# Scheduling of the per-pair mixture-weight loads and the block-load wait in the sync engine's main loop

A Trainium2 kernel in raw Bass, reviewed for correctness before it was run.

## The reference

~~~python
import numpy as np
import jax
import jax.numpy as jnp
def _softmax(x, axis=-1):
    return jax.nn.softmax(x, axis=axis)
def _gelu(x):
    return jax.nn.gelu(x, approximate=True)
def _silu(x):
    return jax.nn.silu(x)
def _sigmoid(x):
    return jax.nn.sigmoid(x)
def _layernorm(x, axis=-1, eps=1e-05):
    m = jnp.mean(x, axis=axis, keepdims=True)
    v = jnp.var(x, axis=axis, keepdims=True)
    return (x - m) / jnp.sqrt(v + eps)
def _scatter_add(tgt, idx, src, axis=0):
    return tgt.at[idx].add(src)
def _segment_sum(src, seg, n):
    return jax.ops.segment_sum(src, seg, n)
kernel_name = 'mk_adaln_ffn_d2_seqx_r4_91ae7b'
def setup_inputs(seed: int=0):
    np.random.seed(seed)
    _w = jnp.asarray
    def _rec_inputs():
        import jax
        import jax.numpy as jnp
        _rk = jax.random.key(seed)
        x = -0.000125 + 0.9999 * jax.random.normal(jax.random.fold_in(_rk, 1), (32, 64, 1024), jnp.float32)
        _lenS = 64 - jax.random.randint(jax.random.fold_in(_rk, 7), (32,), 0, max(1, 64 // 4) + 1, jnp.int32)
        _lenS2 = 64 - jax.random.randint(jax.random.fold_in(_rk, 8), (32,), 0, max(1, 64 // 4) + 1, jnp.int32)
        cond_128 = 0.0061147 + 1.02565 * jax.random.normal(jax.random.fold_in(_rk, 11), (32, 128), jnp.float32)
        fside_S_0 = -0.022604 + 0.987366 * jax.random.normal(jax.random.fold_in(_rk, 12), (64,), jnp.float32)
        return (x, cond_128, fside_S_0)
    x, cond_128, fside_S_0 = _rec_inputs()
    def _L0_cond_setup():
        import jax, jax.numpy as jnp
        import numpy as np
        from jax import lax
        N, C_IN, L = (32, 64, 1024)
        C_OUT, K, GROUPS = (64, 9, 4)
        C_DIM, PAD, STRIDE = (128, 4, 1)
        key = jax.random.key(seed)
        k1, k2, k3, k4, k5 = jax.random.split(key, 5)
        x = jax.random.normal(k1, (N, C_IN, L), dtype=jnp.float32)
        c = jax.random.normal(k2, (N, C_DIM), dtype=jnp.float32)
        weight = jax.random.normal(k3, (C_OUT, C_IN // GROUPS, K), dtype=jnp.float32)
        c_weight = jax.random.normal(k4, (C_OUT, C_DIM), dtype=jnp.float32)
        bias = jax.random.normal(k5, (C_OUT,), dtype=jnp.float32)
        return {'x': x, 'c': c, 'weight': weight, 'c_weight': c_weight, 'bias': bias}
    _L0_cond_all = _L0_cond_setup()
    _L0_cond_in = {k: v for k, v in _L0_cond_all.items() if k in ('weight', 'c_weight')}
    del _L0_cond_all
    def _L0_ffn_setup():
        import jax, jax.numpy as jnp
        import numpy as np
        RANKS = (8, 16, 32, 64)
        TOPK = 1
        SCALING = 1.0 / 4
        key = jax.random.key(seed)
        ks = jax.random.split(key, 7)
        D_IN, D_OUT, MAX_R, N_RANKS = (1024, 1024, 64, len(RANKS))
        B_, S_ = (4, 512)
        return {'hidden_states': jax.random.normal(ks[0], (B_, S_, D_IN), jnp.float32), 'W': jax.random.normal(ks[1], (D_OUT, D_IN), jnp.float32) * 0.02, 'b': jax.random.normal(ks[2], (D_OUT,), jnp.float32) * 0.02, 'A': jax.random.normal(ks[3], (MAX_R, D_IN), jnp.float32) * 0.02, 'B': jnp.zeros((D_OUT, MAX_R), jnp.float32) + jax.random.normal(ks[4], (D_OUT, MAX_R), jnp.float32) * 0.02, 'gate_w': jax.random.normal(ks[5], (N_RANKS, D_IN), jnp.float32) * 0.02, 'gate_b': jax.random.normal(ks[6], (N_RANKS,), jnp.float32) * 0.02}
    _L0_ffn_all = _L0_ffn_setup()
    _L0_ffn_in = {k: v for k, v in _L0_ffn_all.items() if k in ('W', 'b', 'A', 'B', 'gate_w', 'gate_b')}
    del _L0_ffn_all
    def _L1_cond_setup():
        import jax, jax.numpy as jnp
        import numpy as np
        K = 8
        T = 1.0
        D_EMBD = 128
        IN_C = 64
        OUT_C = 64
        BS = 32
        H = 1024
        HID = 128
        key = jax.random.key(seed)
        ks = jax.random.split(key, 10)
        s = lambda fan_in: 1.0 / np.sqrt(fan_in)
        return {'x': jax.random.normal(ks[0], (BS, IN_C, H), dtype=jnp.float32), 'embedding': jax.random.normal(ks[1], (BS, D_EMBD), dtype=jnp.float32), 'W0': jax.random.normal(ks[2], (D_EMBD, HID), dtype=jnp.float32) * s(D_EMBD), 'b0': jnp.zeros((HID,), dtype=jnp.float32), 'W1': jax.random.normal(ks[3], (HID, HID), dtype=jnp.float32) * s(HID), 'b1': jnp.zeros((HID,), dtype=jnp.float32), 'W2': jax.random.normal(ks[4], (HID, K), dtype=jnp.float32) * s(HID), 'b2': jnp.zeros((K,), dtype=jnp.float32), 'weight': jax.random.normal(ks[5], (K, OUT_C, IN_C, 1), dtype=jnp.float32) * s(IN_C), 'bias_k': jax.random.normal(ks[6], (K, OUT_C), dtype=jnp.float32) * 0.1}
    _L1_cond_all = _L1_cond_setup()
    _L1_cond_in = {k: v for k, v in _L1_cond_all.items() if k in ('W0', 'b0', 'W1', 'b1', 'W2', 'b2', 'weight', 'bias_k')}
    del _L1_cond_all
    def _L1_ffn_setup():
        import jax, jax.numpy as jnp
        import numpy as np
        def sparsemax(z):
            E = z.shape[-1]
            z_sorted = -jnp.sort(-z, axis=-1)
            z_cum = jnp.cumsum(z_sorted, axis=-1)
            k = jnp.arange(1, E + 1, dtype=z.dtype)
            support = 1.0 + k * z_sorted > z_cum
            k_z = jnp.sum(support, axis=-1, keepdims=True)
            tau_sum = jnp.take_along_axis(z_cum, k_z.astype(jnp.int32) - 1, axis=-1)
            tau = (tau_sum - 1.0) / k_z.astype(z.dtype)
            return jnp.maximum(z - tau, 0.0)
        key = jax.random.key(seed)
        ks = jax.random.split(key, 6)
        B, S, D_IN, D_OUT, E, R = (8, 512, 1024, 1024, 8, 16)
        x = jax.random.normal(ks[0], (B, S, D_IN), dtype=jnp.float32)
        W_base = jax.random.normal(ks[1], (D_OUT, D_IN), dtype=jnp.float32) * D_IN ** (-0.5)
        b_base = jax.random.normal(ks[2], (D_OUT,), dtype=jnp.float32) * 0.01
        W_router = jax.random.normal(ks[3], (E, D_IN), dtype=jnp.float32) * D_IN ** (-0.5)
        b_router = jnp.zeros((E,), dtype=jnp.float32)
        lora_A = jax.random.normal(ks[4], (E, D_IN, R), dtype=jnp.float32) * D_IN ** (-0.5)
        lora_B = jnp.zeros((E, R, D_OUT), dtype=jnp.float32)
        return {'x': x, 'W_base': W_base, 'b_base': b_base, 'W_router': W_router, 'b_router': b_router, 'lora_A': lora_A, 'lora_B': lora_B}
    _L1_ffn_all = _L1_ffn_setup()
    _L1_ffn_in = {k: v for k, v in _L1_ffn_all.items() if k in ('W_base', 'b_base', 'W_router', 'b_router', 'lora_A', 'lora_B')}
    del _L1_ffn_all
    return {'x': x, 'cond_128': cond_128, 'fside_S_0': fside_S_0, 'L0_cond_weight': _L0_cond_in['weight'], 'L0_cond_c_weight': _L0_cond_in['c_weight'], 'L0_ffn_W': _L0_ffn_in['W'], 'L0_ffn_b': _L0_ffn_in['b'], 'L0_ffn_A': _L0_ffn_in['A'], 'L0_ffn_B': _L0_ffn_in['B'], 'L0_ffn_gate_w': _L0_ffn_in['gate_w'], 'L0_ffn_gate_b': _L0_ffn_in['gate_b'], 'L1_cond_W0': _L1_cond_in['W0'], 'L1_cond_b0': _L1_cond_in['b0'], 'L1_cond_W1': _L1_cond_in['W1'], 'L1_cond_b1': _L1_cond_in['b1'], 'L1_cond_W2': _L1_cond_in['W2'], 'L1_cond_b2': _L1_cond_in['b2'], 'L1_cond_weight': _L1_cond_in['weight'], 'L1_cond_bias_k': _L1_cond_in['bias_k'], 'L1_ffn_W_base': _L1_ffn_in['W_base'], 'L1_ffn_b_base': _L1_ffn_in['b_base'], 'L1_ffn_W_router': _L1_ffn_in['W_router'], 'L1_ffn_b_router': _L1_ffn_in['b_router'], 'L1_ffn_lora_A': _L1_ffn_in['lora_A'], 'L1_ffn_lora_B': _L1_ffn_in['lora_B']}
def reference(x, cond_128, fside_S_0, L0_cond_weight, L0_cond_c_weight, L0_ffn_W, L0_ffn_b, L0_ffn_A, L0_ffn_B, L0_ffn_gate_w, L0_ffn_gate_b, L1_cond_W0, L1_cond_b0, L1_cond_W1, L1_cond_b1, L1_cond_W2, L1_cond_b2, L1_cond_weight, L1_cond_bias_k, L1_ffn_W_base, L1_ffn_b_base, L1_ffn_W_router, L1_ffn_b_router, L1_ffn_lora_A, L1_ffn_lora_B):
    import jax
    import jax.numpy as jnp
    def _L0_cond_ref(x, c, weight, c_weight, bias):
        import jax, jax.numpy as jnp
        import numpy as np
        from jax import lax
        N, C_IN, L = (32, 64, 1024)
        C_OUT, K, GROUPS = (64, 9, 4)
        C_DIM, PAD, STRIDE = (128, 4, 1)
        out = lax.conv_general_dilated(x, weight, window_strides=(STRIDE,), padding=[(PAD, PAD)], dimension_numbers=('NCH', 'OIH', 'NCH'), feature_group_count=GROUPS)
        ctx = jnp.einsum('nd,od->no', c, c_weight)
        out = out + ctx[:, :, None] + bias[None, :, None]
        return out
    def _L0_ffn_ref(hidden_states, W, b, A, B, gate_w, gate_b):
        import jax, jax.numpy as jnp
        import numpy as np
        RANKS = (8, 16, 32, 64)
        TOPK = 1
        SCALING = 1.0 / 4
        bsz, seq, d_in = hidden_states.shape
        out = jnp.einsum('bsd,od->bso', hidden_states, W) + b
        x = hidden_states.reshape(-1, d_in)
        scores = x @ gate_w.T + gate_b
        probs = jax.nn.softmax(scores, axis=-1)
        routing_weights, selected = jax.lax.top_k(probs, TOPK)
        routing_weights = routing_weights / jnp.sum(routing_weights, axis=-1, keepdims=True)
        lora_outputs = jnp.stack([x @ A[:r, :].T @ B[:, :r].T for r in RANKS], axis=1)
        sel = jnp.take_along_axis(lora_outputs, selected[:, :, None], axis=1)
        final = jnp.sum(sel * routing_weights[:, :, None], axis=1)
        return out + final.reshape(bsz, seq, -1)
    def _L1_cond_ref(x, embedding, W0, b0, W1, b1, W2, b2, weight, bias_k):
        import jax, jax.numpy as jnp
        import numpy as np
        K = 8
        T = 1.0
        D_EMBD = 128
        IN_C = 64
        OUT_C = 64
        BS = 32
        H = 1024
        HID = 128
        h = jax.nn.gelu(embedding @ W0 + b0, approximate=False)
        h = jax.nn.gelu(h @ W1 + b1, approximate=False)
        att = jax.nn.softmax((h @ W2 + b2) / T, axis=-1)
        agg_w = jnp.einsum('bk,koi->boi', att, weight[..., 0])
        agg_b = att @ bias_k
        out = jnp.einsum('boi,bih->boh', agg_w, x) + agg_b[:, :, None]
        return out
    def _L1_ffn_ref(x, W_base, b_base, W_router, b_router, lora_A, lora_B):
        import jax, jax.numpy as jnp
        import numpy as np
        def sparsemax(z):
            E = z.shape[-1]
            z_sorted = -jnp.sort(-z, axis=-1)
            z_cum = jnp.cumsum(z_sorted, axis=-1)
            k = jnp.arange(1, E + 1, dtype=z.dtype)
            support = 1.0 + k * z_sorted > z_cum
            k_z = jnp.sum(support, axis=-1, keepdims=True)
            tau_sum = jnp.take_along_axis(z_cum, k_z.astype(jnp.int32) - 1, axis=-1)
            tau = (tau_sum - 1.0) / k_z.astype(z.dtype)
            return jnp.maximum(z - tau, 0.0)
        base_out = jnp.einsum('bsd,od->bso', x, W_base) + b_base
        logits = jnp.einsum('bsd,ed->bse', x, W_router) + b_router
        weights = sparsemax(logits)
        h = jnp.einsum('bsd,edr->bser', x, lora_A)
        expert_out = jnp.einsum('bser,bse,ero->bso', h, weights, lora_B)
        return base_out + expert_out
    x = x + _L0_ffn_ref(_L0_cond_ref(x, cond_128, L0_cond_weight, L0_cond_c_weight, fside_S_0), L0_ffn_W, L0_ffn_b, L0_ffn_A, L0_ffn_B, L0_ffn_gate_w, L0_ffn_gate_b)
    x = x + _L1_ffn_ref(_L1_cond_ref(x, cond_128, L1_cond_W0, L1_cond_b0, L1_cond_W1, L1_cond_b1, L1_cond_W2, L1_cond_b2, L1_cond_weight, L1_cond_bias_k), L1_ffn_W_base, L1_ffn_b_base, L1_ffn_W_router, L1_ffn_b_router, L1_ffn_lora_A, L1_ffn_lora_B)
    return x
_drawn_inputs = setup_inputs
def setup_inputs(seed=0):
    import zlib
    import numpy as np
    out = dict(_drawn_inputs(seed))
    spreads = {'L1_cond_b0': (0.0, 0.473),
     'L1_cond_b1': (0.0, 0.334),
     'L1_cond_b2': (0.0, 0.276),
     'L1_ffn_b_router': (0.0, 0.8),
     'L1_ffn_lora_B': (0.0, 0.1)}
    factors = {'L0_ffn_b': 28.623, 'L0_ffn_gate_b': 40.536, 'L1_cond_bias_k': 8.0, 'L1_ffn_b_base': 64.0}
    for name, (base, spread) in spreads.items():
        noise = np.random.default_rng([zlib.crc32(name.encode()), seed]).standard_normal(out[name].shape)
        drawn = base * np.exp(spread * noise) if base else spread * noise
        out[name] = jnp.asarray(drawn.astype(out[name].dtype))
    for name, factor in factors.items():
        out[name] = (out[name] * factor).astype(out[name].dtype)
    return out
~~~

## The kernel before

This version failed with a data race:

~~~text
RaceCondition: Single-core race (core 0)
WRITE(agg) without proper synchronization with prior op WRITE(agg) that updates agg_loaded to 16, but this WRITE only waited on agg_loaded >= 0. Both are SDMA packets (numbered per (queue, engine) ring, over the whole run, in the order their producers registered them): prior is packets on HWDGE queue of SP (qSPDynamicHW) engines 0,1,2,3,4,5,6,7,8,9,10,11,12,13,14,15 (#98 on engine 0); current is packets on HWDGE queue of SP (qSPDynamicHW) engines 0,1,2,3,4,5,6,7,8,9,10,11,12,13,14,15 (#100 on engine 0): same ring (engine 0), but no packet from #98 up to (not including) #100 carries DMB or WB,  [cut]
Prior Instruction I-236 :  SP DMACopy out=[dt.float32@agg_set:[[256, 128], [128, 2], [1, 128]]] in=[dt.float32@agg_scratch_set:[[128, 128], [16384, 2], [1, 128]]] queue=qSPDynamicHW mode=Copy oob_is_err=True cce_op=AluOpType.bypass single_packet=False ant_dge_precooked=True  update:S[agg_loaded]+=16
Current Instruction I-240 :  SP DMACopy wait:S[agg_stored]>=16 out=[dt.float32@agg_set:[[256, 128], [128, 2], [1, 128]]] in=[dt.float32@agg_scratch_set:[[128, 128], [16384, 2], [1, 128]]] queue=qSPDynamicHW mode=Copy oob_is_err=True cce_op=AluOpType.bypass single_packet=False ant_dge_precooked=True  update:S[agg_loaded]+=16
~~~

Parts that the change does not touch are left out, as marked.

~~~python
from contextlib import ExitStack
import numpy as np
import concourse.bass as bass
from concourse import mybir
F32 = mybir.dt.float32
F32R = mybir.dt.float32r
ALU = mybir.AluOpType
ACT = mybir.ActivationFunctionType
AX_X = mybir.AxisListType.X
P = 128
NB, CH, D = 32, 64, 1024
TILES = NB * CH // P
PAIRS = TILES // 2
NCH = D // P
HK = NCH // 2
BANK = 512
GROUPS, TAPS, PAD = 4, 9, 4
GC = CH // GROUPS
POS = P // GC
QB = D // POS
QX = QB + 1
TOEP = 2 * POS + POS - 1
RANK = 64
RANKS = (8, 16, 32, 64)
HID0 = RANK + len(RANKS)
BIAS_HI, BIAS_LO = 64, 96
ROWS0 = BIAS_LO + 1
EXP, ER = 8, 16
HID1 = EXP * ER + EXP
W0COLS, W1COLS = D + HID0, D + HID1
HALF = (432, 464)
PLAIN = (W0COLS - 2 * HALF[0], W1COLS - 2 * HALF[1])
REST = (D - 2 * HALF[0], D - 2 * HALF[1])
HMAX, PMAX = max(HALF), max(PLAIN)
# ... lines 35 to 38 left out
SLOTS = 7
P1, P2, P3, P4, P5, P6, P7 = range(7)
KMIX = 8
OQ = P // (2 * KMIX)
MIXES = CH // OQ
EMB = 128
WARM, WARM_WEIGHTS = 7, 6
PK_C = 0
PK_CW = PK_C + NB
# ... lines 48 to 51 left out
PACK = PK_B0 + 2
RW_FS = 0
RW_GB = RW_FS + CH
RW_B2 = RW_GB + len(RANKS)
RW_RB = RW_B2 + KMIX
ROW = RW_RB + EXP
PREP_JOBS = ((), ((0, B11), (2, B21)), ((3, B22), (0, T1)), ((1, T3), (3, T2)), ((2, T4),))
PREP_BASE = 5 * HK
PREP_STEPS = PREP_BASE + 7
PREP_FIRST, PREP_LAST = 1, 6
PREP_A_PAIR = 5
STAGES = 4
# ... lines 64 to 67 left out
def layer(g):
    return g // PAIRS
def build(nc, x, xblk, toep, wcat0, bcat0, bias0, wcat1, bcat1, b_base, pack, rows, mixw, bias_k, out):
    x_t = x.rearrange("(t n) c h -> t (n c) h", n=2)
    out_t = out.rearrange("(t n) c h -> t (n c) h", n=2)
    def scratch(name, shape):
        return nc.dram_tensor(name, shape, F32, kind="Internal").ap()
# ... lines 75 to 81 left out
    with ExitStack() as ctx:
        def sb(name, shape, dt=F32):
            return ctx.enter_context(nc.sbuf_tensor(name, shape, dt))
        def bank(name):
            return ctx.enter_context(nc.psum_tensor(name, [P, BANK], F32))
        def sem(name):
            return ctx.enter_context(nc.semaphore(name))
# ... lines 89 to 130 left out
        with nc.sbuf_tensor("w_raw", [P, NCH, W0COLS], F32) as w_raw:
# ... lines 132 to 149 left out
        wp_loaded, lb_loaded = sem("wp_loaded"), sem("lb_loaded")
        ctx_stored, aggb_stored, agg_stored = sem("ctx_stored"), sem("aggb_stored"), sem("agg_stored")
        prep_raw = sem("prep_raw")
        prep_stored = [sem(f"prep_stored{i}") for i in range(STAGES)]
# ... lines 154 to 159 left out
        alo_done = [sem(f"alo_done{i}") for i in range(4)]
        s_sum = sem("s_sum")
        shi_done = [sem(f"shi_done{i}") for i in range(4)]
        slo_done = [sem(f"slo_done{i}") for i in range(4)]
        uthi_done, uthi_second, utlo_done = sem("uthi_done"), sem("uthi_second"), sem("utlo_done")
        prep_hi, prep_lo, prep_sum = sem("prep_hi"), sem("prep_lo"), sem("prep_sum")
        mix_done, sum_done = sem("mix_done"), sem("sum_done")
        dense0_done = sem("dense0_done")
        pl_done = sem("pl_done")
        p_done = [sem(f"p{i + 1}_done") for i in range(7)]
        c11_done, c12_done, c21_done, c22_done = sem("c11_done"), sem("c12_done"), sem("c21_done"), sem("c22_done")
        q_done = [sem("q0_done"), sem("q1_done")]
        took_p1, took_p5, took_u2, took_w = sem("took_p1"), sem("took_p5"), sem("took_u2"), sem("took_w")
        fin11, fin12, fin21, fin22 = sem("fin11"), sem("fin12"), sem("fin21"), sem("fin22")
        finq = [sem("finq0"), sem("finq1")]
        x_biased = [sem(f"x_biased{q}") for q in range(4)]
        gate_op, gate_max, exp_done = sem("gate_op"), sem("gate_max"), sem("exp_done")
        gated, ut_done = sem("gated"), sem("ut_done")
        consts = sem("consts")
        ctx_mm, ctx_sum = sem("ctx_mm"), sem("ctx_sum")
        mlp_mm, mlp_h = sem("mlp_mm"), sem("mlp_h")
        att_op, att_exp, att_t, att_copied = sem("att_op"), sem("att_exp"), sem("att_t"), sem("att_copied")
        att_diag_done = sem("att_diag_done")
        agg_mm, agg_zero, agg_read = sem("agg_mm"), sem("agg_zero"), sem("agg_read")
        aggb_mm, aggb_copied = sem("aggb_mm"), sem("aggb_copied")
        block = ctx.enter_context(nc.Block())
        LAST = 2 * PAIRS - 1
        GATE0, GATE1 = 7, 6
        N_CONSTS = 9 + EXP
        CONVS = 2 * TILES
        def hi(part):
            return part.bitcast(F32)
        def region(q, l):
            return q // 2, *((0, HALF[l]) if q % 2 == 0 else (HALF[l], D))
        def slot_b(part, i, l):
            return part[:, i, :, 0:HALF[l]]
        def raw_block(kc, i):
            h = HALF[0]
            return w_raw[:, kc + HK * (i // 2), h * (i % 2):h * (i % 2) + h]
        def prep_block(i):
            return praw[:, HMAX * i:HMAX * i + HMAX]
        def prep_job(step, n):
            if step < PREP_BASE:
                kc = step // 5
                i, slot = PREP_JOBS[step % 5][n]
                return HMAX * i, HMAX, wb_d[:, slot, :, kc, :]
            if step < PREP_BASE + 3:
                at = HMAX * (2 * (step - PREP_BASE - 1) + n)
                return at, HMAX, wp_d[:, :, at:at + HMAX]
            at = HMAX * (2 * (step - PREP_BASE - 4) + n)
            width = min(HMAX, D - at)
            return at, width, lb_d[:, :, at:at + width]
        def prep_sums_needed(step):
            done = min(step, PREP_BASE)
            return done // 5 * 4 + (0, 0, 1, 3, 4)[done % 5]
        def prep_loads(step):
            done = min(step // 5 + 1, HK) * 32
            return done + 16 * (step >= PREP_BASE) + 16 * (step >= PREP_BASE + 3)
        def a_free(eng, op, g):
            if g == 1:
                eng.wait_ge(dense0_done, 1 + op // 2)
            elif g > 1:
                if op == A11:
                    eng.wait_ge(p_done[P1], g - 1)
                if op == A12:
                    eng.wait_ge(p_done[P2], g - 1)
                if op == A21:
                    eng.wait_ge(pl_done, 2 * g)
                if op == A22:
                    eng.wait_ge(p_done[P4], g - 1)
        S_ORDER = (S1, S3, S2, S4)
        @block.sync
        def _(sp):
            def load_blocks(T):
                if T < TILES:
                    sp.dma_start(blk[T % 2][:, :], xblk[T]).then_inc(blk_loaded[T % 2], 16)
                elif T < 2 * TILES:
                    sp.dma_start(blk[T % 2][:, 0:D], x1_t[T - TILES]).then_inc(blk_loaded[T % 2], 16)
            def load_rows(g):
                if g <= LAST:
                    l = layer(g)
                    src = (ctx_d, aggb_d)[l].rearrange("(g n) c -> g (n c)", n=4)[g - PAIRS * l]
                    sp.dma_start(ctx_row[:, :, :].rearrange("p t c -> p (t c)"),
                                 src.partition_broadcast(P)).then_inc(ctx_loaded, 16)
            def load_agg(g):
                if PAIRS <= g <= LAST:
                    t = 2 * (g - PAIRS)
                    sp.dma_start(agg[:, :, :], agg_d[t:t + 2].rearrange("t p c -> p t c")).then_inc(agg_loaded, 16)
            def load_w(k):
                sp.dma_start(w_raw[:, k, :], wcat0[:, k, :]).then_inc(w_loaded[k], 16)
            def load_x(q, g):
                l = layer(g)
                s, a, b = region(q, l)
                sp.dma_start(xs[s][:, a:b], (x_t, x1_t)[l][2 * (g - PAIRS * l) + s][:, a:b]).then_inc(x_loaded[q], 16)
            def store_x(q, g):
                l = layer(g)
                s, a, b = region(q, l)
                sp.dma_start((x1_t, out_t)[l][2 * (g - PAIRS * l) + s][:, a:b], xs[s][:, a:b]).then_inc(x_stored[q], 16)
            def stored(q, g):
                sp.wait_ge(x_stored[q], 16 * (g + 1))
            sp.dma_start(pk[:, :], pack).then_inc(s_pk, 16)
            load_blocks(0)
            for g in range(GROUPS):
                src = bass.AP(toep.tensor, g * GC * TOEP * GC, [[TOEP * GC, GC], [GC, POS], [1, 2 * P]])
                sp.dma_start(filt[:, g, :], src).then_inc(s_filt[g], 16)
            for k in range(4):
                load_w(k)
            sp.wait_ge(ctx_sum, 1)
            sp.dma_start(ctx_d, ctx_sb[:, :]).then_inc(ctx_stored, 16)
            load_blocks(1)
            for k in range(4, NCH):
                load_w(k)
            sp.dma_start(bias_raw[BIAS_HI:ROWS0, :], bias0).then_inc(s_bias0, 16)
            sp.dma_start(xs[1][:, :], bcat0).then_inc(s_lb, 16)
            load_x(0, 0)
            load_x(1, 0)
            sp.wait_ge(mix_done, 2)
            load_blocks(2)
            sp.wait_ge(ctx_stored, 16)
            sp.wait_ge(sum_done, 4)
            load_rows(1)
            load_blocks(3)
            sp.wait_ge(bias_split, 1)
            sp.dma_start(mixw_sb[:, :, :], mixw).then_inc(s_mixw, 16)
            sp.wait_ge(lblo_done, 1)
            load_x(2, 0)
            load_x(3, 0)
            sp.wait_ge(aggb_copied, 1)
            sp.dma_start(aggb_d, aggb_sb[:, :]).then_inc(aggb_stored, 16)
            sp.wait_ge(fin11, 1)
            store_x(0, 0)
            sp.wait_ge(fin12, 1)
            sp.wait_ge(finq[0], 1)
            store_x(1, 0)
            sp.wait_ge(mix_done, 6)
            load_blocks(4)
            stored(0, 0)
            load_x(0, 1)
            stored(1, 0)
            load_x(1, 1)
            sp.wait_ge(fin21, 1)
            store_x(2, 0)
            sp.wait_ge(fin22, 1)
            sp.wait_ge(finq[1], 1)
            store_x(3, 0)
            sp.wait_ge(agg_read, 4)
            sp.dma_start(agg_d.rearrange("t p c -> p t c"),
                         praw[:, :].rearrange("p (t c) -> p t c", c=P)).then_inc(agg_stored, 16)
            sp.wait_ge(mix_done, 8)
            load_blocks(5)
            sp.wait_ge(sum_done, 8)
            load_rows(2)
            stored(2, 0)
            load_x(2, 1)
            stored(3, 0)
            load_x(3, 1)
            sp.wait_ge(aggb_stored, 16)
            for g in range(1, LAST + 1):
                if g > 1:
                    sp.wait_ge(fin22, g)
                    sp.wait_ge(finq[1], g)
                    store_x(3, g - 1)
                    sp.wait_ge(fin12, g)
                    store_x(1, g - 1)
                    stored(3, g - 1)
                    stored(1, g - 1)
                    if g == PAIRS:
                        for q in (0, 1, 3, 2):
                            load_x(q, g)
                    else:
                        load_x(3, g)
                        load_x(1, g)
                if g == PAIRS - 1:
                    sp.wait_ge(pl_done, 2 * PAIRS)
                    for part, half in ((wp_hi, 0), (wp_lo, 1)):
                        sp.dma_start(hi(part[:, :, :].rearrange("p k c -> p (k c)")), wp_d[half]).then_inc(wp_loaded, 16)
                    for i, product in ((B11, P1), (B21, P2)):
                        sp.wait_ge(p_done[product], g)
                        for part, half in ((wb_hi, 0), (wb_lo, 1)):
                            sp.dma_start(hi(part[:, i, :, :]), wb_d[half, i]).then_inc(slot_loaded[i], 16)
                sp.wait_ge(mix_done, 2 * (2 * g + 2) + 2) if g < LAST else None
                if g < LAST:
                    load_blocks(2 * g + 4)
                if g == PAIRS - 1:
                    for i, product in ((T4, P4), (T1, P5)):
                        sp.wait_ge(p_done[product], g)
                        for part, half in ((wb_hi, 0), (wb_lo, 1)):
                            sp.dma_start(hi(part[:, i, :, :]), wb_d[half, i]).then_inc(slot_loaded[i], 16)
                sp.wait_ge(fin11, g + 1)
                store_x(0, g)
                stored(0, g)
                if g < LAST and g + 1 != PAIRS:
                    load_x(0, g + 1)
                if g < LAST:
                    sp.wait_ge(mix_done, 2 * (2 * g + 3) + 2)
                    load_blocks(2 * g + 5)
                    load_agg(g + 2)
                    sp.wait_ge(sum_done, 2 * (2 * g + 3) + 2)
                    load_rows(g + 2)
                if g == PAIRS - 2:
                    sp.wait_ge(agg_stored, 16)
                    load_agg(PAIRS)
                if g == PAIRS - 1:
                    sp.dma_start(bbase, b_base.partition_broadcast(P)).then_inc(s_bbase, 16)
                    sp.wait_ge(p_done[P6], g)
                    for part, half in ((wb_hi, 0), (wb_lo, 1)):
                        sp.dma_start(hi(part[:, T2, :, :]), wb_d[half, T2]).then_inc(slot_loaded[T2], 16)
                sp.wait_ge(fin21, g + 1)
                store_x(2, g)
                stored(2, g)
                if g < LAST and g + 1 != PAIRS:
                    load_x(2, g + 1)
                if g == PAIRS - 1:
                    for i, product in ((T3, P7), (B22, P3)):
                        sp.wait_ge(p_done[product], g)
                        for part, half in ((wb_hi, 0), (wb_lo, 1)):
                            sp.dma_start(hi(part[:, i, :, :]), wb_d[half, i]).then_inc(slot_loaded[i], 16)
                    sp.wait_ge(c12_done, g + 1)
                    sp.wait_ge(c22_done, g + 1)
                    for part, half in ((lb_hi, 0), (lb_lo, 1)):
                        sp.dma_start(hi(part[:, :]), lb_d[half]).then_inc(lb_loaded, 16)
            sp.wait_ge(fin22, LAST + 1)
            sp.wait_ge(finq[1], LAST + 1)
            store_x(3, LAST)
            sp.wait_ge(fin12, LAST + 1)
            sp.wait_ge(finq[0], LAST + 1)
            store_x(1, LAST)
            for q in range(4):
                stored(q, LAST)
        @block.gpsimd
        def _(pool):
            pool.memset(ones[:, :], 1.0).then_inc(consts, 1)
            pool.memset(ident[:, :], 0.0).then_inc(consts, 1)
            pool.wait_ge(consts, 2)
            pool.affine_select(out=ident[:, :], in_=ident[:, :], compare_op=ALU.not_equal, fill=1.0, base=0,
                               pattern=[[-1, P]], channel_multiplier=1).then_inc(consts, 1)
            pool.affine_select(out=diag[:, :], in_=ones[:, 0:2 * OQ], compare_op=ALU.is_ge, fill=0.0, base=0,
                               pattern=[[-KMIX, 2 * OQ]], channel_multiplier=1).then_inc(consts, 1)
            pool.wait_ge(consts, 4)
            pool.affine_select(out=diag[:, :], in_=diag[:, :], compare_op=ALU.is_ge, fill=0.0, base=KMIX - 1,
                               pattern=[[KMIX, 2 * OQ]], channel_multiplier=-1).then_inc(consts, 1)
            for k in range(EXP):
                pool.memset(inv_k[:, k:k + 1], 1.0 / (k + 1)).then_inc(consts, 1)
            pool.memset(keep[:, 0:1], 1.0).then_inc(consts, 1)
            pool.wait_ge(consts, N_CONSTS - 3)
            pool.memset(hi(ut_lo[RANK:P, :, :]), 0.0).then_inc(consts, 1)
            pool.wait_ge(consts, N_CONSTS - 2)
            pool.memset(hi(ut_lo[BIAS_HI:BIAS_HI + 1, :, :]), 1.0).then_inc(consts, 1)
            pool.wait_ge(consts, N_CONSTS - 1)
            pool.memset(hi(ut_lo[BIAS_LO:BIAS_LO + 1, :, :]), 1.0).then_inc(consts, 1)
            pool.wait_ge(consts, N_CONSTS)
            pool.wait_ge(lbhi_done, 1)
            pool.tensor_tensor(lb_lo[BIAS_LO:ROWS0, :], bias_raw[BIAS_LO:ROWS0, :], hi(lb_lo[BIAS_LO:ROWS0, :]),
                               ALU.subtract).then_inc(bias_split, 1)
            pool.wait_ge(bias_split, 1)
            for kc in range(HK):
                pool.wait_ge(wlo_done, 2 * (kc + HK) + 1)
                pool.tensor_tensor(raw_block(kc, 0), raw_block(kc, 1), raw_block(kc, 0), ALU.subtract).then_inc(t_sum, 1)
                pool.tensor_tensor(raw_block(kc, 1), raw_block(kc, 3), raw_block(kc, 1), ALU.subtract).then_inc(t_sum, 1)
                pool.wait_ge(t_sum, 4 * kc + 2)
                pool.tensor_tensor(raw_block(kc, 3), raw_block(kc, 3), raw_block(kc, 0), ALU.subtract).then_inc(t_sum, 1)
                pool.wait_ge(t_sum, 4 * kc + 3)
                pool.tensor_tensor(raw_block(kc, 2), raw_block(kc, 2), raw_block(kc, 3), ALU.subtract).then_inc(t_sum, 1)
            for i in (T1, T2, T3, T4):
                pool.wait_ge(tlo_done[i], HK)
            pool.memset(praw[:, :], 0.0).then_inc(agg_zero, 1)
            def sums(g):
                n = 4 * (g - 1)
                pool.wait_ge(alo_done[A21], g + 1)
                pool.wait_ge(alo_done[A22], g + 1)
                pool.tensor_tensor(mixed[:, A22, :, :], mixed[:, A21, :, :], mixed[:, A22, :, :], ALU.add).then_inc(s_sum, 1)
                pool.wait_ge(alo_done[A11], g + 1)
                pool.wait_ge(s_sum, n + 1)
                pool.tensor_tensor(mixed[:, A21, :, :], mixed[:, A11, :, :], mixed[:, A21, :, :], ALU.subtract).then_inc(s_sum, 1)
                pool.wait_ge(s_sum, n + 2)
                pool.tensor_tensor(mixed[:, A11, :, :], mixed[:, A22, :, :], mixed[:, A11, :, :], ALU.subtract).then_inc(s_sum, 1)
                pool.wait_ge(alo_done[A12], g + 1)
                pool.wait_ge(s_sum, n + 3)
                pool.tensor_tensor(mixed[:, A12, :, :], mixed[:, A12, :, :], mixed[:, A11, :, :], ALU.subtract).then_inc(s_sum, 1)
            def prep(step):
                j = prep_jobs_before(step)
                jobs = prep_jobs_before(step + 1) - j
                for n in range(jobs):
                    at, width, _ = prep_job(step, n)
                    stage = (j + n) % STAGES
                    pool.wait_ge(prep_hi, j + n + 1)
                    pool.tensor_tensor(stg_lo[:, stage, 0:width], praw[:, at:at + width], hi(stg_hi[:, stage, 0:width]),
                                       ALU.subtract).then_inc(prep_lo, 1)
                if step >= PREP_BASE or jobs == 0:
                    return
                pool.wait_ge(prep_lo, j + jobs)
                n = step // 5 * 4
                if step % 5 == 1:
                    pool.tensor_tensor(prep_block(0), prep_block(1), prep_block(0), ALU.subtract).then_inc(prep_sum, 1)
                if step % 5 == 2:
                    pool.tensor_tensor(prep_block(1), prep_block(3), prep_block(1), ALU.subtract).then_inc(prep_sum, 1)
                    pool.wait_ge(prep_sum, n + 2)
                    pool.tensor_tensor(prep_block(3), prep_block(3), prep_block(0), ALU.subtract).then_inc(prep_sum, 1)
                if step % 5 == 3:
                    pool.wait_ge(prep_sum, n + 3)
                    pool.tensor_tensor(prep_block(2), prep_block(2), prep_block(3), ALU.subtract).then_inc(prep_sum, 1)
            def add_base(q, g):
                if PAIRS <= g <= LAST:
                    s, a, b = region(q, 1)
                    pool.wait_ge(x_loaded[q], 16 * (g + 1))
                    pool.tensor_tensor(xs[s][:, a:b], xs[s][:, a:b], bbase[:, a:b], ALU.add).then_inc(x_biased[q], 1)
            sums(1)
            for g in range(1, LAST + 1):
                if g == PAIRS:
                    pool.wait_ge(s_bbase, 16)
                    for q in (0, 1, 3, 2):
                        add_base(q, g)
                else:
                    add_base(2, g)
                    add_base(3, g)
                    add_base(1, g)
                if PREP_FIRST <= g <= PREP_LAST:
                    for step in range(PREP_A_PAIR * (g - PREP_FIRST), min(PREP_A_PAIR * (g - PREP_FIRST + 1), PREP_STEPS)):
                        prep(step)
                if g + 1 != PAIRS:
                    add_base(0, g + 1)
                if g < LAST:
                    sums(g + 1)
        @block.scalar
        def _(act):
            def split_w(k):
                i = (B11, B21)[k // HK]
                h = HALF[0]
                act.wait_ge(w_loaded[k], 16)
                act.copy(wb_hi[:, i:i + 2, k % HK, 0:h],
                         w_raw[:, k, 0:2 * h].rearrange("p (i c) -> p i c", i=2)).then_inc(whi_done, 1)
                act.copy(wp_hi[:, k, 0:PLAIN[0]], w_raw[:, k, 2 * h:]).then_inc(whi_done, 1)
            def split_t(i, block_, first=0):
                for kc in range(HK):
                    act.wait_ge(t_sum, 4 * kc + first)
                    act.copy(wb_hi[:, i, kc, 0:HALF[0]], raw_block(kc, block_)).then_inc(thi_done[i], 1)
            def gelu(m):
                act.wait_ge(mlp_mm, m + 1)
                act.activation(hg[:, m, :], b_u[:, NB * m:NB * m + NB], ACT.Gelu,
                               bias=pk[:, PK_B0 + m:PK_B0 + m + 1]).then_inc(mlp_h, 1)
            def split_a(op, g):
                T = 2 * g + op // 2
                if layer(g) == 0:
                    act.wait_ge(sum_done, 2 * T + 2)
                else:
                    act.wait_ge(sum_done, 2 * T + 1 + op % 2)
                a_free(act, op, g)
                act.copy(a_hi[:, op, :, :], mixed[:, op, :, :]).then_inc(ahi_done[op], 1)
            S_AT = {S1: A22, S2: A11, S3: A21, S4: A12}
            S_USER = {S1: P5, S2: P6, S3: P7, S4: P3}
            def split_s(i, g):
                act.wait_ge(s_sum, 4 * (g - 1) + S_ORDER.index(i) + 1)
                if g > 1:
                    act.wait_ge(p_done[S_USER[i]], g - 1)
                act.copy(s_hi[:, i, :, :], mixed[:, S_AT[i], :, :]).then_inc(shi_done[i], 1)
            def split_ut(T):
                s, g = T % 2, T // 2
                act.wait_ge(ut_done, T + 1)
                if g > 0:
                    act.wait_ge((c12_done, c22_done)[s], g)
                act.copy(ut_hi[:, s, :], b_u[:, P * s:P * s + P]).then_inc(uthi_done, 1)
                if T < TILES:
                    act.copy(ut_lo[0:RANK, s, :], b_u[0:RANK, P * s:P * s + P]).then_inc(uthi_second, 1)
            def gate_exp(T):
                if T < TILES:
                    act.wait_ge(gate_max, T + 1)
                    act.activation(ex[:, :], sc[:, 0:4], ACT.Exp, bias=st[:, 0:1],
                                   accum_out=st[:, 1:2]).then_inc(exp_done, 1)
            def prep_store(step):
                j = prep_jobs_before(step)
                for n in range(prep_jobs_before(step + 1) - j):
                    _, width, dst = prep_job(step, n)
                    stage = (j + n) % STAGES
                    act.wait_ge(prep_lo, j + n + 1)
                    act.dma_start(dst[0], hi(stg_hi[:, stage, 0:width])).then_inc(prep_stored[stage], 16)
                    act.dma_start(dst[1], hi(stg_lo[:, stage, 0:width])).then_inc(prep_stored[stage], 16)
            def prep(step):
                if step > PREP_STEPS:
                    return
                if step > 0:
                    prep_store(step - 1)
                if step == PREP_STEPS:
# ... lines 542 to 544 left out
                if jobs == 0:
                    act.wait_ge(agg_stored, 16)
                    if j:
                        act.wait_ge(prep_lo, j)
# ... lines 549 to 554 left out
                    elif step == PREP_BASE:
                        act.dma_start(praw[:, 0:NCH * PMAX].rearrange("p (k c) -> p k c", c=PMAX),
                                      wcat1[:, :, 2 * HMAX:]).then_inc(prep_raw, 16)
                    else:
                        act.dma_start(praw[:, 0:D], bcat1).then_inc(prep_raw, 16)
                for n in range(jobs):
# ... lines 561 to 640 left out
        def _(dve):
# ... lines 642 to 661 left out
            def sum_mix(T, n):
# ... lines 663 to 669 left out
                if g > 0:
                    dve.wait_ge(ctx_loaded, 16 * g)
                dve.wait_ge(mix_done, 2 * T + n + 1)
                src = mix_bank(T, n)
                if T < TILES:
                    row = ctx_row[:, s:s + 1, CH * n:CH * n + CH].to_broadcast([P, POS, CH])
                    dst = mixed[:, 2 * s:2 * s + 2, :, CH * n:CH * n + CH].rearrange("p q a c -> p (q a) c")
                    dve.tensor_tensor(dst, src[:, :].rearrange("p (a c) -> p a c", c=CH), row, ALU.add).then_inc(sum_done, 1)
                else:
                    row = ctx_row[:, s:s + 1, :].to_broadcast([P, HK, P])
                    dve.tensor_tensor(mixed[:, 2 * s + n, :, :], src[:, :].rearrange("p (a c) -> p a c", c=P), row,
# ... lines 681 to 685 left out
            S_AT = {S1: A22, S2: A11, S3: A21, S4: A12}
# ... lines 687 to 690 left out
            def split_ut(T):
# ... lines 692 to 694 left out
                if T < TILES:
                    dve.tensor_tensor(ut_hi[RANK:P, s, :], src[RANK:P, :], hi(ut_hi[RANK:P, s, :]),
                                      ALU.subtract).then_inc(utlo_done, 1)
                else:
                    dve.tensor_tensor(ut_lo[:, s, :], src, hi(ut_hi[:, s, :]), ALU.subtract).then_inc(utlo_done, 1)
            def gate0(T):
# ... lines 701 to 711 left out
                link(dve.tensor_tensor_scan(pm[:, 0:4], sc[:, 0:4], sc[:, 0:4], -3.4e38, ALU.max, ALU.max))
                dve.tensor_scalar(st[:, 0:1], pm[:, 3:4], -1.0, None, ALU.mult).then_inc(gate_max, 1)
                link(dve.tensor_scalar(keep[:, 1:4], pm[:, 0:3], pm[:, 3:4], None, ALU.is_lt))
                dve.wait_ge(exp_done, T + 1)
                link(dve.reciprocal(st[:, 2:3], st[:, 1:2]))
                link(dve.reciprocal(st[:, 3:4], st[:, 2:3]))
                link(dve.tensor_tensor(st[:, 4:5], st[:, 2:3], st[:, 3:4], ALU.mult))
                link(dve.tensor_scalar(kw[:, 0:4], keep[:, :], st[:, 4:5], None, ALU.mult))
                r0 = 0
                for j, r in enumerate(RANKS):
                    dve.tensor_scalar(u_sb[:, s, :].rearrange("p (d r) -> p d r", d=2)[:, :, r0:r],
                                      hid[:, r0:r].unsqueeze(1).to_broadcast([P, 2, r - r0]),
                                      kw[:, j:j + 1], None, ALU.mult).then_inc(gated, 1)
                    r0 = r
            def gate1(T):
# ... lines 727 to 746 left out
            def gate(T):
                if T < TILES:
                    gate0(T)
                else:
                    gate1(T)
            def take(src, q, g, done):
# ... lines 753 to 755 left out
                if l == 0:
                    dve.wait_ge(x_loaded[q], 16 * (g + 1))
                else:
                    dve.wait_ge(x_biased[q], g - PAIRS + 1)
                dve.tensor_tensor(xs[s][:, a:b], src[:, 0:HALF[l]], xs[s][:, a:b], ALU.add).then_inc(done, 1)
            def take_plain(s, g):
                l = layer(g)
                q = 2 * s + 1
                if l == 0:
                    dve.wait_ge(x_loaded[q], 16 * (g + 1))
                else:
                    dve.wait_ge(x_biased[q], g - PAIRS + 1)
                dve.wait_ge(q_done[s], g + 1)
                dve.tensor_tensor(xs[s][:, 2 * HALF[l]:D], b_p[s][:, 0:REST[l]], xs[s][:, 2 * HALF[l]:D],
# ... lines 770 to 781 left out
            dve.wait_ge(att_op, 2)
            dve.tensor_scalar(stat[:, 1:2], stat[:, 0:1], -1.0, None, ALU.mult).then_inc(att_op, 1)
            dve.wait_ge(ctx_sum, 2)
            sum_mix(0, 0)
# ... lines 786 to 788 left out
            dve.tensor_scalar(att_rep[:, :, :], att[:, 1, :].unsqueeze(1).to_broadcast([NB, 2 * OQ, KMIX]),
                              stat[:, 3:4], None, ALU.mult).then_inc(att_op, 1)
            sum_mix(0, 1)
            split_w(0)
# ... lines 793 to 895 left out
        def _(pe):
            def conv_half(T, n, dst_bank, between=None):
                s = T % 2
                pe.wait_ge(blk_loaded[s], 16 * (T // 2) + 16)
                for g in range(GROUPS):
# ... lines 901 to 904 left out
                    for side in range(2):
                        taps = filt[:, g, (1 - side) * P:(2 - side) * P].rearrange("p (a c) -> p a c", c=GC)
                        ins = pe.matmul(dst, blk[s][:, at + side:at + side + QB], taps,
                                        start=(side == 0), stop=(side == 1))
                    if g == 1 and between is not None:
                        between()
                ins.then_inc(mix_done, 1)
            def mix_half(T, b, dst_bank):
                s = T % 2
                pe.wait_ge(blk_loaded[s], 16 * (T // 2) + 16)
                pe.wait_ge(agg_loaded, 16 * (T // 2 - PAIRS) + 16)
                for c in range(HK):
                    k = HK * b + c
                    ins = pe.matmul(dst_bank[:, c * P:(c + 1) * P], blk[s][:, k * P:(k + 1) * P], agg[:, s, :],
                                    start=True, stop=True)
                ins.then_inc(mix_done, 1)
            def mixture(T, n, dst_bank):
                if T < TILES:
                    conv_half(T, n, dst_bank)
                else:
                    mix_half(T, n, dst_bank)
            def plain(T):
                s, g = T % 2, T // 2
                l = layer(g)
                if g == PAIRS:
                    pe.wait_ge(wp_loaded, 32)
                pe.wait_ge(finq[s], g)
# ... lines 932 to 941 left out
            def product(g, n, dst_bank, x_hi, x_lo, i, first=True):
                l = layer(g)
                if g == PAIRS:
                    pe.wait_ge(slot_loaded[i], 32)
                dst = dst_bank[:, 0:HALF[l]]
# ... lines 947 to 966 left out
            def lora(T, dst_bank, a, b, done):
# ... lines 968 to 970 left out
                if T < TILES:
                    pe.matmul(dst, ut_hi[:, s, :], lb_hi[:, a:b], start=False, stop=False, skip_group_check=True)
                    pe.wait_ge(uthi_second, T + 1)
                    ins = pe.matmul(dst, ut_lo[0:ROWS0, s, :], lb_lo[0:ROWS0, a:b], start=False, stop=True,
                                    skip_group_check=True)
                else:
                    pe.matmul(dst, ut_hi[:, s, :], lb_hi[:, a:b], start=False, stop=False, skip_group_check=True)
                    pe.matmul(dst, ut_hi[:, s, :], lb_lo[:, a:b], start=False, stop=False, skip_group_check=True)
# ... lines 979 to 1014 left out
            for n in range(5):
                c = pk[:, PK_C:PK_C + NB] if n == 0 else pk[:, PK_C + n - 1:PK_C + n].to_broadcast([P, P])
                ins = pe.matmul(b_z[0:NB if n == 0 else P, CH * n:CH * n + CH], c, pk[:, PK_CW:PK_CW + CH],
                                start=True, stop=True)
            ins.then_inc(ctx_mm, 1)
# ... lines 1020 to 1083 left out
            for g in range(1, LAST + 1):
# ... lines 1085 to 1089 left out
                if g == 1:
                    pe.wait_ge(sum_done, 6)
                else:
                    pe.wait_ge(fin22, g)
                product_a(g, P1, b_x, A11, B11)
# ... lines 1095 to 1100 left out
                if g == 1:
                    pe.wait_ge(agg_read, 2)
                else:
                    pe.wait_ge(fin12, g)
                if g < LAST:
                    mixture(t1 + 2, 1, b_y)
                turn_u(t2)
                if g == 1:
                    pe.wait_ge(agg_read, 4)
                    pe.wait_ge(tlo_done[T4], HK)
                else:
                    pe.wait_ge(took_w, g - 1)
                product_a(g, P4, b_w, A22, T4)
# ... lines 1114 to 1117 left out
                product_s(g, P5, b_y, S1, T1)
                if g == PAIRS:
                    pe.wait_ge(lb_loaded, 32)
                lora(t1, b_z, 0, h, c11_done)
# ... lines 1122 to 1142 left out
_OUT = (NB, CH, D)
def _layout(inp):
# ... lines 1145 to 1158 left out
    pack = np.concatenate([a["cond_128"].T, a["L0_cond_c_weight"].T, a["L1_cond_W0"], a["L1_cond_W1"],
                           a["L1_cond_W2"], a["L1_cond_b0"][:, None], a["L1_cond_b1"][:, None]], axis=1)
    rows = np.concatenate([a["fside_S_0"], a["L0_ffn_gate_b"], a["L1_cond_b2"], a["L1_ffn_b_router"]])
    mixw = np.zeros((2, OQ, KMIX, MIXES, 2, CH), np.float32)
# ... lines 1163 to 1168 left out
def kernel(**inputs):
# ... lines 1170 to 1173 left out
    for name, a in _layout(inputs).items():
        a = np.ascontiguousarray(a)
        arrays[f"in_{name}"] = a
        aps[name] = nc.dram_tensor(f"in_{name}", a.shape, mybir.dt.from_np(a.dtype), kind="ExternalInput").ap()
    out = nc.dram_tensor("out_dram", _OUT, F32, kind="ExternalOutput").ap()
# ... lines 1179 to 1181 left out
~~~

## The change

The second layer's mixed 1x1 weights are built once, stored to a DRAM scratch (`agg_d`), and streamed back one pair at a time into the single SBUF buffer `agg`. The sync queue should load each of the eight second-layer pairs exactly once, after the tensor engine has finished with the previous pair's weights. The first load must also come after the scratch store has landed. The revision folds the first pair's load into the regular `load_agg(g + 2)` call, with its store wait in front, and turns a conditional-expression wait into a plain `if` block.

~~~diff
--- before.py
+++ after.py
@@ -336,10 +336,10 @@
                     for i, product in ((B11, P1), (B21, P2)):
                         sp.wait_ge(p_done[product], g)
                         for part, half in ((wb_hi, 0), (wb_lo, 1)):
                             sp.dma_start(hi(part[:, i, :, :]), wb_d[half, i]).then_inc(slot_loaded[i], 16)
-                sp.wait_ge(mix_done, 2 * (2 * g + 2) + 2) if g < LAST else None
-                if g < LAST:
+                if g < LAST:
+                    sp.wait_ge(mix_done, 2 * (2 * g + 2) + 2)
                     load_blocks(2 * g + 4)
                 if g == PAIRS - 1:
                     for i, product in ((T4, P4), (T1, P5)):
                         sp.wait_ge(p_done[product], g)
@@ -352,14 +352,13 @@
                     load_x(0, g + 1)
                 if g < LAST:
                     sp.wait_ge(mix_done, 2 * (2 * g + 3) + 2)
                     load_blocks(2 * g + 5)
+                    if g == PAIRS - 2:
+                        sp.wait_ge(agg_stored, 16)
                     load_agg(g + 2)
                     sp.wait_ge(sum_done, 2 * (2 * g + 3) + 2)
                     load_rows(g + 2)
-                if g == PAIRS - 2:
-                    sp.wait_ge(agg_stored, 16)
-                    load_agg(PAIRS)
                 if g == PAIRS - 1:
                     sp.dma_start(bbase, b_base.partition_broadcast(P)).then_inc(s_bbase, 16)
                     sp.wait_ge(p_done[P6], g)
                     for part, half in ((wb_hi, 0), (wb_lo, 1)):
~~~

## The check

The check is the build for the chip, then a run in the instruction-level simulator with its race detector on. The run must end, and the outputs must be finite and agree with the reference within bounds. The ways it can end:

A. it passes
B. a data race: two accesses to the same memory (SBUF, PSUM or DRAM) that nothing orders, a PSUM bank conflict among them
C. a semaphore race: a wait that different increments can meet, or an increment or clear that is not ordered with a wait and can change what the wait sees
D. deadlock or hang: instructions wait on each other for ever, whether the build finds the cycle, the simulator stops, or the run times out
E. NaN or inf turns up in an output or on the way
F. wrong values: finite, but they differ from the reference by more than the check allows
G. a read of memory that was never written or still holds another tile's data, or an access out of bounds
H. the build refuses the kernel: no space, an operand or instruction that the hardware rules do not allow, or a check of the builder such as low-precision accumulation
I. the chip stops the program with an error

## The review, before the run

Constants: TILES = 16, PAIRS = 8, LAST = 15. The loop runs g = 1..15.

**Number of `agg` loads.** `load_agg(g)` acts only for `PAIRS <= g <= LAST`. With `load_agg(g + 2)` under `if g < LAST`, it fires at g = 6..13 for pairs 8..15. At g = 14 the argument is 16 and it does nothing. In the old code g = 6 issued pair 8 twice, which is the reported write against write. Now there are eight loads, so `agg_loaded` ends at 128. `mix_half` waits for `16 * (T // 2 - PAIRS) + 16`, which is 16 for T = 16, 17 and 128 for T = 30, 31. Counts match.

**Overwriting `agg` while it is read.** The load at trip g follows `sp.wait_ge(mix_done, 2 * (2 * g + 3) + 2)`. Each tile adds two, so this means tile 2g+3, the last tile of pair g+1, has finished. At g = 7 the value is 36: tiles 16 and 17 are done before pair 9 arrives. Those matmuls themselves waited on `agg_loaded`, so load-to-load order runs through the tensor engine. The DMA-engines page of the Trainium skill says a shared queue is not a substitute for waiting on the first DMA's completion semaphore; this chain does not rely on the queue. At most one load is in flight, so no wait on `agg_loaded` can be met by the wrong increment.

**Scratch read after write.** At g = 6 `sp.wait_ge(agg_stored, 16)` now precedes the only first load. The store was issued before the loop, so the wait cannot block for ever. Later loads follow it in program order. The store view `t p c -> p t c` and the load view agree, and tile index `2 * (g - PAIRS)` plus `s` is what `mix_half` reads. The old run executed one such load without complaint about shape, aliasing or the scratch.

**The rewritten `mix_done` wait.** Same condition, value and place; only the form changed. The last use is g = 14, needing 62 and then 64, and 32 tiles times two gives 64.

**Deadlock.** Tile 16's mixture, in trip 7, needs block 16 and `agg` pair 8, both issued at trip 6. Tile 18 needs block 18 and pair 9, issued at trip 7. Trip 7 waits on `pl_done` 16, products at 7, and `c12_done`/`c22_done` at 8, all from pair-7 work that needs no later sync load. `p_done` starts at pair 1, consistent with `a_free`, so 7 is pair 7.

**Layer boundary.** `load_x(q, 8)` comes after `stored` for all four regions of pair 7, two in trip 7 and two at the top of trip 8. The changed split (432 to 464) is therefore safe. `x_biased` gets one increment per region and pair. `load_rows` gives 15 increments, matching `16 * g`.

**`store_x(1, g - 1)` without `finq[0]`.** Safe if the first tile's plain take precedes the second's on the vector engine, since `finq[1]` is awaited. Trips 2 to 6 went through this in the earlier run.

**Least trusted.** The code the old run had not yet reached: the weight reload at trip 7. Sync reads `wp_d`, `wb_d` and `lb_d` without waiting on `prep_stored` itself. The order must come from an activation- or vector-engine wait in omitted lines, carried through `pl_done`, `p_done` or `c12_done`. The final jobs have no later stage reuse to force such a wait. `bbase` may share memory with another buffer, but by then all convolutions are done. The pool's prep is also done, through `sums(7)` and `p_done[P5]`. None of this is altered by the change.

**Numerics and build.** No arithmetic, shape or allocation changes, and the previous version built. Second-layer values were not confirmed by the earlier run.

Chances: A 0.68, B 0.13, C 0.03, D 0.04, E 0.01, F 0.06, G 0.03, H 0.01, I 0.01.

Forecast: A.

## The result

The version failed with a data race.

~~~text
RaceCondition: Single-core race (core 0)
READ(lb_scratch) without proper synchronization with prior op WRITE(lb_scratch) that updates prep_stored0 to 272, but this READ only waited on prep_stored0 >= 256. Both are SDMA packets (numbered per (queue, engine) ring, over the whole run, in the order their producers registered them): prior is packets on HWDGE queue of Activation (qActDynamicHW) engines 0,1,2,3,4,5,6,7,8,9,10,11,12,13,14,15 (#76 on engine 0); current is packets on HWDGE queue of SP (qSPDynamicHW) engines 0,1,2,3,4,5,6,7,8,9,10,11,12,13,14,15 (#129 on engine 0): different DMA queues, and nothing but a waited semaphore orders [cut]
Prior Instruction I-1447 : ACT DMACopy wait:S[prep_lo]>=33 out=[dt.float32@lb_scratch_set:[[1024, 128], [1, 464]]] in=[dt.float32@stg_hi_set:[[1856, 128], [1, 464]]] queue=qActDynamicHW mode=Copy oob_is_err=True cce_op=AluOpType.bypass single_packet=False ant_dge_precooked=True  update:S[prep_stored0]+=16
Current Instruction I-293 :  SP DMACopy wait:S[c22_done]>=8 out=[dt.float32@lb_hi_set:[[1024, 128], [1, 1024]]] in=[dt.float32@lb_scratch_set:[[1024, 128], [1, 1024]]] queue=qSPDynamicHW mode=Copy oob_is_err=True cce_op=AluOpType.bypass single_packet=False ant_dge_precooked=True  update:S[lb_loaded]+=16
~~~

## The repair

A later version passed the same check. Against the failing version:

~~~diff
--- before.py
+++ after.py
@@ -51,19 +51,19 @@
 PK_B0 = PK_W2 + KMIX
 PACK = PK_B0 + 2
 RW_FS = 0
 RW_GB = RW_FS + CH
 RW_B2 = RW_GB + len(RANKS)
 RW_RB = RW_B2 + KMIX
 ROW = RW_RB + EXP
 PREP_JOBS = ((), ((0, B11), (2, B21)), ((3, B22), (0, T1)), ((1, T3), (3, T2)), ((2, T4),))
 PREP_BASE = 5 * HK
-PREP_STEPS = PREP_BASE + 7
+PREP_STEPS = PREP_BASE + 6
 PREP_FIRST, PREP_LAST = 1, 6
 PREP_A_PAIR = 5
 STAGES = 4
 def prep_jobs_before(step):
     done = min(step, PREP_BASE)
     n = done // 5 * 7 + (0, 0, 2, 4, 6)[done % 5]
     return n + (0, 0, 2, 4, 4, 6, 7, 7)[max(step - PREP_BASE, 0)]
 def layer(g):
     return g // PAIRS
@@ -324,18 +324,21 @@
                     stored(3, g - 1)
                     stored(1, g - 1)
                     if g == PAIRS:
                         for q in (0, 1, 3, 2):
                             load_x(q, g)
                     else:
                         load_x(3, g)
                         load_x(1, g)
                 if g == PAIRS - 1:
+                    jobs = prep_jobs_before(PREP_STEPS)
+                    for stage in range(STAGES):
+                        sp.wait_ge(prep_stored[stage], 32 * len(range(stage, jobs, STAGES)))
                     sp.wait_ge(pl_done, 2 * PAIRS)
                     for part, half in ((wp_hi, 0), (wp_lo, 1)):
                         sp.dma_start(hi(part[:, :, :].rearrange("p k c -> p (k c)")), wp_d[half]).then_inc(wp_loaded, 16)
                     for i, product in ((B11, P1), (B21, P2)):
                         sp.wait_ge(p_done[product], g)
                         for part, half in ((wb_hi, 0), (wb_lo, 1)):
                             sp.dma_start(hi(part[:, i, :, :]), wb_d[half, i]).then_inc(slot_loaded[i], 16)
                 if g < LAST:
                     sp.wait_ge(mix_done, 2 * (2 * g + 2) + 2)
~~~

## Which parts matter

Each of these was run through the same check:

- only the part of the repair at lines 60 to 60 (from `PREP_STEPS = PREP_BASE + 7`) of the failing version: failed with a data race, as before
- only the part of the repair at lines 333 to 333 (from `sp.wait_ge(pl_done, 2 * PAIRS)`) of the failing version: failed with a semaphore race ("SemaphoreRace: The program ends on core 0 but no engine of the core is ordered after these semaphore increments. Wait for each on core 0 before the program ends (a plain Pool drain also waits for Pool's own DMAs): /   semaphore $143 prep_raw: Activation (I-1476) (incremented it to 176)")

## Why

The reported race is between Activation's stores into the scratch `lb_d` and sync's reload from it. The edit to the `agg` loads did not cause it. The earlier run stopped at the second `agg` load, which comes before this point, and in this version the `agg` race is gone.

The producer is `prep_store`. It waits on `prep_lo`, a compute increment, and issues `act.dma_start(dst[0], hi(stg_hi[:, stage, 0:width])).then_inc(prep_stored[stage], 16)` and its `dst[1]` twin. Its `prep_stored` increments, not `prep_lo`, tell that the bytes have landed. The consumer, in sync's trip `g == PAIRS - 1`, waits for `c12_done` and `c22_done` and then reads `lb_d[half]`. The printed sync block waits nowhere on `prep_stored`.

The numbers fit the message. HK = 4 gives PREP_BASE = 20. `prep_jobs_before`, printed with the repair, gives 28 at step 20, 32 at step 24, 34 at step 25 and 35 at step 26. Step 24 therefore holds jobs 32 and 33 (columns 0:464 and 464:928 of `lb_d`), and step 25 holds job 34 (the last 96 columns).

Job 32 uses stage 0, which jobs 0, 4, …, 28 used before it. Eight jobs with two stores each bring `prep_stored0` to 256. Job 32 waits for `prep_lo` 33, and its first store raises the semaphore to 272. The message shows exactly this: `prep_lo]>=33`, width 464, 272 against 256.

The observed 256 is what a stage-reuse wait would carry, in lines left out. Jobs 31 to 34 are the last users of stages 3, 0, 1 and 2, so no reuse follows them. `c22_done` cannot stand in: a chain through an engine that only issued a DMA carries the issue, not the landing. The DMA page of the Trainium skill gives the completion semaphore as the ordering a kernel author has.

The repair's wait loop before `sp.wait_ge(pl_done, 2 * PAIRS)` removes this. With 35 jobs it waits for 288, 288, 288 and 256, which are the full totals, so it is a real completion order and not a silencing of the check. Run alone, it cleared the data race and the program reached its end.

There a second, independent fault showed: `prep_raw` incremented to 176 with no engine ordered after it. With `PREP_STEPS = PREP_BASE + 7`, step 26 is a step. The table entries for steps 26 and 27 are both 7, so it has zero jobs, and a zero-job step is a raw-load step. It is neither below PREP_BASE nor equal to it, so it takes the `else` branch and loads `bcat1` into `praw` again.

The needed loads total 4 * 32 + 16 + 16 = 160, which is also the largest value `prep_loads` returns. The surplus load makes 176. `PREP_BASE + 6` drops that step, and the job count stays 35. Run alone, this line left the data race as it was. Each part cures its own fault, and both are needed to pass.

Not settled: sync reads `wp_d` earlier in the same trip, and job 31, the last of stage 3, wrote its end, yet the tool named `lb_d`. One candidate is that Activation's next DMA, the step-23 `bcat1` load, takes `prep_raw` to 160, and a wait on that could cover the earlier stores of the same engines. No run shows this. The repair's stage-3 wait covers the read in any case.

## On a chip

Yes in principle: the DMA page of the Trainium skill says the ordering a kernel author has between dependent DMAs is a wait for the full completion count, so sync could fetch stale `lb_d` columns into `lb_hi` or `lb_lo` and give wrong second-layer values without an error. How often it would happen is not shown. For the surplus `prep_raw` load, no harm on a chip is shown.

## The review in hindsight

The review found the cause and chose another letter. Under "Least trusted" it wrote that sync reads "`wp_d`, `wb_d` and `lb_d` without waiting on `prep_stored` itself" and that "The final jobs have no later stage reuse to force such a wait". That is the fault.

The step that went wrong is "The order must come from an activation- or vector-engine wait in omitted lines". A completion wait there was possible, but it was supposed and given most of the weight. The printed code spoke against it. Sync itself waits on `ctx_stored`, `aggb_stored`, `agg_stored` and `x_stored` before reading back the other scratches, and `prep_stored` is the one it skips. Working out 35 jobs (seven per `kc` in `PREP_JOBS`, four for `wp_d`, three for `lb_d`) over 4 stages would have given 256 by reuse against the 288 needed on stages 0 to 2.

"None of this is altered by the change" is true but gives no comfort, since the earlier run had stopped before trip 7.

The review did not count `prep_raw`. The table in `prep_jobs_before` was among the lines left out, but `prep_job` running out of `lb_d` columns after step 25, the `else` branch and `prep_loads` topping out at 160 point to a surplus load at step 26.

Its account of the `agg` loads was right: that race did not return.

## What to carry to other kernels

For each DRAM scratch written by DMAs and read back by later DMAs, from the same engine or another, find the wait on the store's own completion semaphore and compare it with the full total. Waits made for buffer reuse leave the last store of each slot uncovered. When an earlier run stopped at a race, treat all code after that point as unchecked. At the end of a step table, look for trailing steps whose DMA increments nothing waits for.
